# Class-routed MLPs with LayerNorm and per-domain expert adapters over a batch

A Trainium2 kernel in Tile, and a series of changes to it. Each change is traced through the code, then its result is given.

The batch is sorted by class into tiles of four entries, and a table `tab` built by one-hot matmuls gives each tile its batch numbers and expert rows. Tiles pass through a five-stage pipeline in `body`, where one call works on `cur`, `prev`, `back`, `last` and `fin`, so a tile moves one stage per body. TensorE forms products from fp16 high and low halves into PSUM, ScalarE does the Gelu and copies, Vector and GpSimd do splits and statistics, and DMAs bring x and expert rows and scatter the result. Most buffers are pairs chosen by `p % 2`, while `pdT` and `pup` are single. Four unrolled bodies with setup hooks open class S, nested conditional bodies carry each class on, and `turn` drains one class while it starts the next.

## The inputs

The reference program's inputs, by name, type and shape:

~~~text
x: float32 [128, 64, 256]
itok_B_0_2: int32 [128]
itok_B_0_15: int32 [128]
L0_cond_w1_nr: float32 [256, 256]
L0_cond_b1_nr: float32 [256]
L0_cond_w2_nr: float32 [256, 256]
L0_cond_b2_nr: float32 [256]
L0_cond_w1_tsr: float32 [256, 256]
L0_cond_b1_tsr: float32 [256]
L0_cond_w2_tsr: float32 [256, 256]
L0_cond_b2_tsr: float32 [256]
L0_cond_w1_sr: float32 [256, 512]
L0_cond_b1_sr: float32 [512]
L0_cond_w2_sr: float32 [512, 256]
L0_cond_b2_sr: float32 [256]
L0_cond_w3_sr: float32 [256, 256]
L0_cond_b3_sr: float32 [256]
L0_cond_gamma: float32 [256]
L0_cond_beta: float32 [256]
L1_cond_down_W: float32 [64, 256]
L1_cond_down_b: float32 [64]
L1_cond_up_W: float32 [256, 64]
L1_cond_up_b: float32 [256]
L1_cond_expert_W: float32 [16, 64, 64]
L1_cond_expert_b: float32 [16, 64]
L1_cond_domain_emb: float32 [16, 64]
L1_cond_ln_gamma: float32 [256]
L1_cond_ln_beta: float32 [256]
~~~

## The kernel

This version passes the check below.

~~~python
from contextlib import ExitStack
import numpy as np
import concourse.bass as bass
import concourse.bacc as bacc
import concourse.tile as tile
from concourse import mybir
from concourse.bass_utils import run_bass_kernel_spmd
F32 = mybir.dt.float32
F16 = mybir.dt.float16
I32 = mybir.dt.int32
AF = mybir.ActivationFunctionType
ALU = mybir.AluOpType
AX = mybir.AxisListType
ET = mybir.EngineType
PSUM = bass.MemoryType.PSUM
P = 128
B, S, H, A, E = 128, 64, 256, 64, 16
SC = 64.0
EPS = 1e-5
NE = E + 2
LEAD = 4
NMAX = {"S": 32, "N": 34, "T": 32}
BASE = {"S": 0, "N": 32, "T": 66}
NT = 98
SLOTS = 4 * NT
FAR = 1000.0
BIG = 8192.0
YD = H + A
AHEAD = 3
LAST = 100
class Pack:
    def __init__(self, **parts):
        self.at, n = {}, 0
        for k, a in parts.items():
            self.at[k] = (n, a.shape[1:])
            n += int(np.prod(a.shape[1:]))
        self.array = np.ascontiguousarray(
            np.concatenate([a.reshape(a.shape[0], -1) for a in parts.values()], axis=1)
        )
    def view(self, t, k):
        n, shape = self.at[k]
        v = t[:, n : n + int(np.prod(shape))]
        if len(shape) == 2:
            v = v.rearrange("p (a b) -> p a b", a=shape[0])
        return v
def layout(x, itok_B_0_2, itok_B_0_15, **w):
    f = lambda a: np.ascontiguousarray(np.asarray(a))
    w = {k.replace("L0_cond_", "").replace("L1_cond_", ""): f(v) for k, v in w.items()}
    two = lambda a: f(a.reshape(-1, P, a.shape[1]).transpose(1, 0, 2))
    col = lambda a: f(a.reshape(-1, P).T)
    rep = lambda a, n=P: f(np.broadcast_to(a.reshape(1, -1), (n, a.size)))
    r = np.arange(P, dtype=np.float32)
    packs = {
        "ids": Pack(cls=f(itok_B_0_2).reshape(B, 1), dom=f(itok_B_0_15).reshape(B, 1)),
        "pc": Pack(tri=(r[:, None] < r[None, :]).astype(np.float32), bid=r[:, None],
                   ident=np.eye(P, dtype=np.float32)),
        "pd": Pack(dwT=two(w["down_W"].T), gamc=col(w["gamma"]), betc=col(w["beta"]),
                   dwb=np.tile(w["down_b"], 2).reshape(P, 1), b1s=col(w["b1_sr"]), b2s=col(w["b2_sr"]),
                   b1n=col(w["b1_nr"]), b1t=col(w["b1_tsr"]), bocs=col(w["b3_sr"]), bocn=col(w["b2_nr"]),
                   boct=col(w["b2_tsr"])),
        "w1s": Pack(w=two(w["w1_sr"])),
        "wos": Pack(wo=two(w["w3_sr"]), woT=two(w["w3_sr"].T)),
        "w2s": Pack(w=two(w["w2_sr"])),
        "wn": Pack(w1=two(w["w1_nr"]), wo=two(w["w2_nr"]), woT=two(w["w2_nr"].T)),
        "wt": Pack(w1=two(w["w1_tsr"]), wo=two(w["w2_tsr"]), woT=two(w["w2_tsr"].T)),
        "rows": Pack(gam=rep(w["gamma"], 1), lng=rep(w["ln_gamma"], 1), lnb=rep(w["ln_beta"], 1)),
        "brow": Pack(s=rep(w["b3_sr"], 1), n=rep(w["b2_nr"], 1), t=rep(w["b2_tsr"], 1),
                     upb=rep(w["up_b"], 1), beta=rep(w["beta"], 1)),
        "ex": Pack(w=f(np.concatenate([w["expert_W"]] * 2, axis=1).transpose(1, 0, 2))),
        "eb": Pack(b=f(w["expert_b"].T), emb=f(w["domain_emb"].T)),
        "upT": Pack(w=f(np.concatenate([w["up_W"].T, w["up_W"].T], axis=0))),
    }
    arrays = {"xT": f(f(x).reshape(B, S, 2, P).transpose(0, 3, 2, 1)).reshape(B, P, 2 * S)}
    arrays.update({k: p.array for k, p in packs.items()})
    return arrays, packs
class Builder:
    def __init__(self, tc, nc, d, packs, out):
        self.tc, self.nc, self.d, self.packs, self.out = tc, nc, d, packs, out
    def sb(self, name, shape, dt=F32):
        return self.sp.tile(shape, dt, name=name)
    def load(self, name, eng=None, dt=F32, rows=None):
        src = self.d[name]
        n = rows or src.shape[0]
        t = self.sb("i_" + name, [n, src.shape[1]], dt)
        (eng or self.nc.sync).dma_start(t, src.to_broadcast([n, src.shape[1]]) if rows else src)
        pack = self.packs[name]
        return {k: pack.view(t, k) for k in pack.at}
    def build(self):
        tc = self.tc
        with ExitStack() as es:
            es.enter_context(tc.manual_schedule())
            self.sp = es.enter_context(tc.tile_pool(name="sp", bufs=1))
            self.pp = es.enter_context(tc.tile_pool(name="pp", bufs=1, space=PSUM))
            self.y = [self.pp.tile([P, 2, 512], F32, name=f"y{i}") for i in range(2)]
            self.hid = [self.pp.tile([P, 512], F32, name=f"hid{i}") for i in range(2)]
            self.pdT = self.pp.tile([P, 2, P], F32, name="pdT")
            self.pup = self.pp.tile([P, 2, H], F32, name="pup")
            dp = es.enter_context(tc.tile_pool(name="dp", bufs=1, space=bass.MemoryType.DRAM))
            self.utd = dp.tile([NE, P, 2 * H], F16, name="utd")
            self.buffers()
            self.prologue()
            self.cascade()
    def buffers(self):
        t2 = lambda n, s, dt=F32: [self.sb(f"{n}{i}", s, dt) for i in range(2)]
        self.xr = [self.sb(f"xr{i}", [P, 4, 2 * S]) for i in range(AHEAD + 1)]
        self.xfirst = {(c, p): self.sb(f"xf{c}{p}", [P, 4, 2 * S]) for c in "NT" for p in range(AHEAD)}
        self.xh, self.xl = t2("xh", [P, 2, 256], F16), t2("xl", [P, 2, 256], F16)
        self.g, self.gh, self.gl = t2("g", [P, 2, 256]), t2("gh", [P, 2, 256], F16), t2("gl", [P, 2, 256], F16)
        self.s1g = self.sb("s1g", [P, 4, 256])
        self.s1h, self.s1l = self.sb("s1h", [P, 4, 256], F16), self.sb("s1l", [P, 4, 256], F16)
        self.st1, self.st2 = t2("st1", [P, 6]), t2("st2", [P, 6])
        self.v, self.rs, self.nm1 = t2("v", [P, 4]), t2("rs", [P, 4]), t2("nm1", [P, 2])
        self.ds = t2("ds", [P, 2, 2, A])
        self.zt = t2("zt", [P, 2, H])
        self.hg, self.t1, self.t2 = t2("hg", [P, 2, P]), t2("t1", [P, 2, P], F16), t2("t2", [P, 2, P], F16)
        self.u = t2("u", [P, 4, 2 * H], F16)
        self.y2, self.o = t2("y2", [P, 2, H]), t2("o", [P, 2, H])
        self.idx, self.lu = self.sb("idx", [P, LEAD], I32), self.sb("lu", [1, 4], I32)
    def split(self, src, hi, lo, scale=SC, dve=False):
        nc = self.nc
        if dve:
            nc.vector.tensor_scalar(hi, src, scale, None, ALU.mult)
        else:
            nc.scalar.activation(hi, src, AF.Copy, scale=scale)
        nc.vector.scalar_tensor_tensor(lo, src, scale, hi, ALU.mult, ALU.subtract)
    def split_pool(self, src, wide, hi, lo):
        nc = self.nc
        nc.scalar.activation(wide, src, AF.Copy, scale=SC)
        nc.scalar.activation(hi, src, AF.Copy, scale=SC)
        nc.gpsimd.tensor_tensor(lo, wide, hi, ALU.subtract)
    def prologue(self):
        nc, sb = self.nc, self.sb
        V = nc.vector
        ids = self.load("ids", dt=I32)
        pc = self.load("pc", eng=nc.scalar)
        exw = self.load("ex")["w"]
        upT = self.upT = self.load("upT", eng=nc.scalar)["w"]
        pd = self.pd = self.load("pd", eng=nc.scalar)
        w1s = self.load("w1s", eng=nc.scalar)["w"]
        w2s = self.load("w2s", eng=nc.scalar)["w"]
        self.ident, self.bid, self.tri = pc["ident"], pc["bid"], pc["tri"]
        rowS = sb("rowS", [P, 128])
        nc.gpsimd.iota(rowS, [[1, 128]], base=-int(FAR), channel_multiplier=0, allow_small_or_imprecise_dtypes=True)
        self.mhalf = sb("mhalf", [P, 4])
        nc.gpsimd.memset(self.mhalf, -0.5)
        warm = sb("warm", [P, 4])
        nc.scalar.activation(warm, self.mhalf, AF.Gelu)
        self.ut = sb("ut", [P, NE, 2 * H], F16)
        nc.gpsimd.memset(self.ut[A:P, :, H : 2 * H], 0.0)
        row = sb("row", [P, SLOTS])
        nc.gpsimd.iota(row, [[1, SLOTS]], base=0, channel_multiplier=0, allow_small_or_imprecise_dtypes=True)
        ones = sb("ones", [P, P])
        nc.gpsimd.memset(ones, 1.0)
        avg = sb("avg", [P, P])
        nc.gpsimd.memset(avg, 1.0 / H)
        base = sb("base", [P, 4])
        nc.gpsimd.memset(base[:, 0:1], 0.0)
        nc.gpsimd.memset(base[:, 1:2], 4.0 * BASE["N"])
        nc.gpsimd.memset(base[:, 2:3], 4.0 * BASE["T"])
        self.one16 = sb("one16", [P, P], F16)
        nc.gpsimd.memset(self.one16, 1.0)
        for i in range(2):
            nc.gpsimd.memset(self.t1[i][A:P], 1.0)
        m = sb("m", [P, 4])
        V.tensor_scalar(m[:, 0:1], ids["cls"], 2, None, ALU.is_equal)
        bid16 = sb("bid16", [P, 1], F16)
        V.tensor_copy(bid16, self.bid)
        pr, pr2 = self.hid
        nc.tensor.matmul(pr[:, 0:1], self.tri, m[:, 0:1], start=True, stop=True)
        dS = sb("dS", [P, 1])
        V.scalar_tensor_tensor(dS, m[:, 0:1], -FAR, pr[:, 0:1], ALU.mult, ALU.add)
        oh = sb("oh", [P, SLOTS], F16)
        V.tensor_scalar(oh[:, 0:128], rowS, dS, None, ALU.is_equal)
        nc.tensor.matmul(pr2[0:1, 0:128], bid16, oh[:, 0:128], start=True, stop=True)
        self.tx = sb("tx", [1, 128], I32)
        V.tensor_copy(self.tx, pr2[0:1, 0:128])
        for p in range(AHEAD):
            self.fetch_x("S", p, self.values(self.tx[:, 4 * p : 4 * p + 4], B - 1))
            if p == 0:
                self.late_wos = self.load("wos")
        self.eb = self.load("eb")
        self.brow = self.sb("brow", [33, 5 * H])
        nc.sync.dma_start(self.brow, self.d["brow"].to_broadcast([33, 5 * H]))
        rk, ms = sb("rk", [P, 8]), sb("ms", [P, 1])
        ti, ti2 = sb("ti", [P, 4], I32), sb("ti2", [P, 4], I32)
        tf = self.tf = sb("tf", [P, 4])
        cnt = sb("cnt", [P, 3])
        cnti = self.cnti = sb("cnti", [P, 6], I32)
        dest, ev = sb("dest", [P, 1]), sb("ev", [P, 4])
        ev16 = sb("ev16", [P, 1], F16)
        dg = sb("dg", [P, 2, A])
        dgc = self.dgc = sb("dgc", [P, 2, A])
        pdt = self.pdT.rearrange("p a b -> p (a b)")
        b32 = sb("b32", [P, P], F16)
        self.idh, self.idl = sb("idh", [P, 2, P + A], F16), sb("idl", [P, 2, A], F16)
        def ranks():
            nc.tensor.matmul(pr[:, 0:4], self.tri, m, start=True, stop=True)
            nc.tensor.matmul(pr[:, 4:8], ones, m, start=True, stop=True)
        def average():
            for k in range(2):
                nc.tensor.matmul(pdt[:, 0:A], avg, dg[:, k], start=(k == 0), stop=(k == 1))
        ts, tt = V.tensor_scalar, V.tensor_tensor
        steps = [
            lambda: ts(m[:, 1:2], ids["cls"], 0, None, ALU.is_equal),
            lambda: ts(m[:, 2:3], ids["cls"], 1, None, ALU.is_equal),
            lambda: ts(ev[:, 0:1], ids["dom"], -1.0, float(E), ALU.max, ALU.min),
            lambda: V.tensor_reduce(ms, m[:, 0:3], AX.X, ALU.add),
            lambda: ts(ev[:, 1:2], ev[:, 0:1], -1.0, E + 1.0, ALU.is_equal, ALU.mult),
            lambda: ts(m[:, 3:4], ms, -1.0, 1.0, ALU.mult, ALU.add),
            ranks,
            lambda: ts(ev[:, 2:3], ev[:, 0:1], float(E), None, ALU.is_equal),
            lambda: ts(b32, self.bid.to_broadcast([P, P]), 32.0, -BIG, ALU.mult, ALU.add),
            lambda: tt(ev[:, 3:4], ev[:, 1:2], ev[:, 2:3], ALU.add),
            lambda: V.tensor_copy(rk, pr[:, 0:8]),
            lambda: tt(ev16, ev[:, 3:4], ev[:, 0:1], ALU.add),
            lambda: ts(ti, rk[:, 4:8], 3.0, None, ALU.add),
            lambda: tt(base[:, 0:3], base[:, 0:3], rk[:, 0:3], ALU.add),
            lambda: ts(ti2, ti, 2, None, ALU.arith_shift_right),
        ]
        steps2 = [
            lambda: V.tensor_copy(tf, ti2),
            lambda: ts(dg[:, 0], pd["dwT"][:, 0], pd["gamc"][:, 0:1], None, ALU.mult),
            lambda: ts(base[:, 3:4], tf[:, 1:2], 4.0, 4.0 * BASE["N"], ALU.mult, ALU.add),
            lambda: (ts(dg[:, 1], pd["dwT"][:, 1], pd["gamc"][:, 1:2], None, ALU.mult), average()),
            lambda: tt(base[:, 3:4], base[:, 3:4], rk[:, 3:4], ALU.add),
            lambda: V.tensor_copy(cnt, tf[:, 0:3]),
            lambda: tt(base, base, m, ALU.mult),
            lambda: tt(cnt[:, 1:2], tf[:, 1:2], tf[:, 3:4], ALU.add),
            lambda: V.tensor_reduce(dest, base, AX.X, ALU.add),
            lambda: ts(cnti[:, 0:3], cnt, float(LEAD), None, ALU.max),
            lambda: ts(oh, row, dest, None, ALU.is_equal),
            lambda: ts(cnti[:, 3:6], cnti[:, 0:3], 1, None, ALU.bitwise_and),
        ]
        for f in steps:
            f()
        ew = self.ew = sb("ew", [P, E, A], F16)
        nc.scalar.activation(ew, exw, AF.Copy, scale=SC)
        V.scalar_tensor_tensor(ew[A:P], exw[A:P], SC, ew[A:P], ALU.mult, ALU.subtract)
        self.uh, self.ul = sb("uh", [P, H], F16), sb("ul", [P, H], F16)
        self.split(upT, self.uh, self.ul)
        w1h, w1l = sb("w1sh", [P, 2, 2 * H], F16), sb("w1sl", [P, 2, 2 * H], F16)
        for k in range(2):
            self.split(w1s[:, k], w1h[:, k], w1l[:, k])
        self.W = {"S1": (w1h, w1l)}
        self.b1s, self.b2s, self.b1t = pd["b1s"], pd["b2s"], pd["b1t"]
        w2h, w2l = sb("w2sh", [P, 4, H], F16), sb("w2sl", [P, 4, H], F16)
        wide = sb("wide", [P, 4, H])
        self.expert_products(range(0, 3))
        for i in range(2):
            sl = slice(2 * i, 2 * i + 2)
            self.split_pool(w2s[:, sl], wide[:, sl], w2h[:, sl], w2l[:, sl])
            if i == 0:
                self.xsplit("S", 0)
        self.W["S2"] = (w2h, w2l)
        for f in steps2:
            f()
        nc.gpsimd.tensor_scalar(self.idh[:, 0, 0:P], self.ident, SC, None, ALU.mult)
        nc.gpsimd.tensor_scalar(self.idh[:, 1, A : A + P], self.ident, SC, None, ALU.mult)
        self.expert_splits(0)
        for k in range(2):
            tt(dgc[:, k], dg[:, k], pdt[:, 0:A], ALU.subtract)
        self.dest_ready = (row, oh, ev16, b32, bid16)
        self.expert_splits(1)
    def tables(self):
        nc, sb, V = self.nc, self.sb, self.nc.vector
        row, oh, ev16, b32, bid16 = self.dest_ready
        p1 = self.pup.rearrange("p a b -> p (a b)")
        nc.tensor.matmul(p1[0:1, 0:SLOTS], bid16, oh, start=True, stop=True)
        self.tab = sb("tab", [1, NT + 1, 8], I32)
        nc.gpsimd.memset(self.tab[:, NT - AHEAD :, 0:4], 0)
        nc.gpsimd.memset(self.tab[:, 0, 4:8], 0)
        V.tensor_copy(self.tab[:, 0 : NT - AHEAD, 0:4],
                      p1[0:1, 4 * AHEAD : SLOTS].rearrange("o (t j) -> o t j", j=4))
        nc.tensor.matmul(p1[0:1, 0:SLOTS], ev16, oh, start=True, stop=True)
        V.tensor_copy(self.tab[:, 1:, 4:8], p1[0:1, 0:SLOTS].rearrange("o (t j) -> o t j", j=4))
    def store_rows(self):
        nc, sb, V = self.nc, self.sb, self.nc.vector
        row, oh, ev16, b32, bid16 = self.dest_ready
        p1 = self.pup.rearrange("p a b -> p (a b)")
        nc.tensor.matmul(p1[:, 0:SLOTS], b32, oh, start=True, stop=True)
        r = sb("r32", [P, 1])
        for j in range(4):
            nc.gpsimd.iota(r[32 * j : 32 * j + 32], [[0, 1]], base=int(BIG), channel_multiplier=1,
                           allow_small_or_imprecise_dtypes=True)
        self.sidx = sb("sidx", [P, NT], I32)
        for j in range(4):
            s = slice(32 * j, 32 * j + 32)
            V.tensor_scalar(self.sidx[s], p1[s, 0:SLOTS].rearrange("p (t j) -> p t j", j=4)[:, :, j], r[s], None, ALU.add)
    def prep_out(self, c, wo, woT):
        nc, sb = self.nc, self.sb
        pdt = self.pup.rearrange("p a b -> p (a b)")
        pb = pdt[:, P : P + A]
        for m in range(2):
            for k in range(2):
                nc.tensor.matmul(
                    pdt[:, m * A : (m + 1) * A], woT[:, k, m * P : (m + 1) * P], self.dgc[:, k],
                    start=(k == 0), stop=(k == 1),
                )
        boc = self.pd["boc" + c]
        for k in range(2):
            nc.tensor.matmul(
                pb[0:33], boc[:, k : k + 1].to_broadcast([P, 33]), self.dgc[:, k], start=(k == 0), stop=(k == 1),
            )
        wd, br = sb(f"wd{c}", [P, 2, A]), sb(f"br{c}", [33, YD])
        nc.vector.tensor_copy(wd, pdt[:, 0 : 2 * A].rearrange("p (m a) -> p m a", m=2))
        nc.vector.tensor_copy(br[:, P : P + A], pb[0:33])
        h, l = sb(f"wo{c}h", [P, 2, YD], F16), sb(f"wo{c}l", [P, 2, YD], F16)
        for s, o in ((slice(0, P), slice(0, P)), (slice(P, H), slice(P + A, YD))):
            self.split(wo[:, :, s], h[:, :, o], l[:, :, o], dve=True)
        self.split(wd, h[:, :, P : P + A], l[:, :, P : P + A], dve=True)
        self.W[c.upper() + "o"] = (h, l)
        n = "snt".index(c) * H
        nc.gpsimd.tensor_copy(br[:, 0:P], self.brow[:, n : n + P])
        nc.gpsimd.tensor_copy(br[:, P + A : YD], self.brow[:, n + P : n + H])
        bh, bl = sb(f"bh{c}", [33, YD], F16), sb(f"bl{c}", [33, YD], F16)
        self.split(br, bh, bl, dve=True)
        bias = sb(f"bias{c}", [P, YD], F16)
        nc.gpsimd.memset(bias, 0.0)
        nc.vector.tensor_copy(bias[0:1], bh[0:1])
        nc.vector.tensor_copy(bias[32:33], bl[32:33])
        self.W[c.upper() + "b"] = bias
    def prep_first(self, c, w):
        h, l = self.sb(f"w1{c}h", [P, 2, H], F16), self.sb(f"w1{c}l", [P, 2, H], F16)
        self.split(w, h, l)
        self.W[c.upper() + "1"] = (h, l)
    def factors(self):
        nc, V, row = self.nc, self.nc.vector, self.dest_ready[0]
        nn = NMAX["N"]
        nf = self.sb("nf", [P, nn])
        V.tensor_scalar(nf, row[:, 0:nn], self.tf[:, 1:2], None, ALU.is_lt)
        self.bn = self.sb("bn", [P, 2, nn])
        for k in range(2):
            V.tensor_scalar(self.bn[:, k], nf, self.pd["b1n"][:, k : k + 1], None, ALU.mult)
        self.sn = self.sb("sn", [P, nn])
        V.tensor_scalar(self.sn, nf, 1.0 / SC, None, ALU.mult)
    def expert_ps(self, i):
        return self.y[i // 2 % 2][:, i % 2].rearrange("p (e f) -> p e f", e=2)
    def expert_products(self, todo):
        nc, ew = self.nc, self.ew
        for i in todo:
            for j in range(2):
                w = ew[:, 2 * i + j]
                o = self.expert_ps(i)[:, j]
                for h in (0, A):
                    nc.tensor.matmul(o[h : h + A], w, self.uh, start=True, stop=False, tile_position=(0, h))
                for h in (0, A):
                    nc.tensor.matmul(o[h : h + A], w[0:A], self.ul[0:A], start=False, stop=True, tile_position=(0, h))
    def expert_splits(self, i):
        nc, ut = self.nc, self.ut
        s = slice(2 * i, 2 * i + 2)
        if i < E // 2:
            src, scale = self.expert_ps(i), 1.0 / SC
        else:
            src, scale = self.upT.unsqueeze(1).to_broadcast([P, 2, H]), SC
        nc.scalar.activation(ut[:, s, 0:H], src, AF.Copy, scale=scale)
        nc.vector.scalar_tensor_tensor(
            ut[0:A, s, H : 2 * H], src[0:A], scale, ut[0:A, s, 0:H], ALU.mult, ALU.subtract)
    def expert_bias(self):
        nc, sb, V, ut = self.nc, self.sb, self.nc.vector, self.ut
        bt = sb("bt", [A, NE])
        exb, emb = self.eb["b"], self.eb["emb"]
        V.tensor_tensor(bt[:, 0:E], exb, emb, ALU.add)
        V.tensor_copy(bt[:, E : E + 1], emb[:, 0:1])
        V.tensor_copy(bt[:, E + 1 : NE], emb[:, E - 1 : E])
        ub, bb = sb("ub", [NE, H]), sb("bb", [NE, H])
        V.tensor_tensor(ub, self.brow[0:NE, 3 * H : 4 * H], self.brow[0:NE, 4 * H : 5 * H], ALU.add)
        ps = self.pup[0:NE, 0]
        nc.tensor.matmul(ps, bt, self.upT[0:A], start=True, stop=True)
        V.tensor_tensor(bb, ps, ub, ALU.add)
        bbh, bbl = sb("bbh", [NE, H], F16), sb("bbl", [NE, H], F16)
        self.split(bb, bbh, bbl)
        nc.sync.dma_start(ut[A : A + 1, :, H : 2 * H], bbh)
        nc.sync.dma_start(ut[A + 1 : A + 2, :, H : 2 * H], bbl)
    def down_bias(self):
        nc, sb, V = self.nc, self.sb, self.nc.vector
        dw2 = sb("dw2", [P, 2, 2, A])
        for j in range(2):
            V.tensor_copy(dw2[:, :, j], self.pd["dwT"])
        pdt = self.pdT.rearrange("p a b -> p (a b)")
        for k in range(2):
            nc.tensor.matmul(
                pdt[:, 0:1], dw2[:, k].rearrange("p a b -> p (a b)"), self.pd["betc"][:, k : k + 1],
                start=(k == 0), stop=(k == 1),
            )
        self.db = sb("db", [P, 1])
        V.tensor_tensor(self.db, pdt[:, 0:1], self.pd["dwb"], ALU.add)
    def read_counts(self):
        _, v = self.nc.values_load_multi_w_load_instructions(
            self.cnti[0:1, 0:6], min_val=0, max_val=max(NMAX.values()),
            skip_runtime_bounds_check_because="tile counts of at most 34",
        )
        self.counts = {
            c: self.nc.s_assert_within(n, LEAD, NMAX[c], skip_runtime_bounds_check_because="at least LEAD, see above")
            for c, n in zip("SNT", v[0:3])
        }
        self.odd = dict(zip("SNT", v[3:6]))
    def values(self, ap, hi, eng=ET.SP):
        _, v = self.nc.values_load_multi_w_load_instructions(
            ap, engines=[eng], min_val=0, max_val=hi,
            skip_runtime_bounds_check_because="batch numbers and expert rows worked out above",
        )
        return v
    def xbuf(self, c, p):
        return self.xfirst.get((c, p), self.xr[p % (AHEAD + 1)])
    def fetch_x(self, c, p, v, which=range(4), eng=None):
        dst = self.xbuf(c, p)
        for j, n in zip(which, v):
            (eng or self.nc.sync).dma_start(dst[:, j], self.d["xT"][bass.ds(n, 1)].rearrange("o p f -> p (o f)"))
    def fetch_first(self, c, p):
        self.fetch_x(c, p, self.values(self.tab[:, BASE[c] + p - AHEAD, 0:4], B - 1))
    def fetch(self, c, p):
        v = self.values(self.tab[:, BASE[c] + p], B - 1)
        if p + AHEAD < NMAX[c]:
            self.fetch_x(c, p + AHEAD, v[0:4])
        return v[4:8]
    def fetch_u(self, c, p, v):
        for j in range(4):
            e = self.nc.s_assert_within(v[j], 0, NE - 1, skip_runtime_bounds_check_because="rows worked out above")
            if c == "S" and p < 2:
                src = self.ut[:, bass.ds(e, 1)].rearrange("p o f -> p (o f)")
            else:
                src = self.utd[bass.ds(e, 1)].rearrange("o p f -> p (o f)")
            self.nc.sync.dma_start(self.u[p % 2][:, j], src)
    def xsplit(self, c, p):
        if p >= NMAX[c]:
            return
        nc = self.nc
        src = self.xbuf(c, p).rearrange("p j (k t) -> p k j t", k=2)
        h = self.xh[p % 2].rearrange("p k (j t) -> p k j t", j=4)
        l = self.xl[p % 2].rearrange("p k (j t) -> p k j t", j=4)
        nc.scalar.activation(h, src, AF.Copy)
        nc.gpsimd.tensor_tensor(l, src, h, ALU.subtract)
    def mm3(self, out, w, m, rhs, nk):
        nc = self.nc
        (wh, wl), (rh, rl) = w, rhs
        n = 0
        for k in range(nk):
            for a, b in ((wh, rh), (wl, rh), (wh, rl)):
                nc.tensor.matmul(out, a[:, k, m * P : (m + 1) * P], b[:, k], start=(n == 0), stop=(n == 3 * nk - 1))
                n += 1
    def L1(self, c, p):
        nc = self.nc
        x = (self.xh[p % 2], self.xl[p % 2])
        for m in range(4 if c == "S" else 2):
            ps = self.hid[m % 2][:, 0:256]
            self.mm3(ps, self.W[c + "1"], m, x, 2)
            if c == "S":
                nc.scalar.activation(self.s1g[:, m], ps, AF.Gelu, bias=self.b1s[:, m : m + 1], scale=1.0 / SC)
                self.hl(self.s1g[:, m], self.s1h[:, m], self.s1l[:, m])
            elif c == "T":
                nc.scalar.activation(self.g[p % 2][:, m], ps, AF.Gelu, bias=self.b1t[:, m : m + 1], scale=1.0 / SC)
            else:
                nc.scalar.activation(
                    self.g[p % 2][:, m], ps, AF.Gelu, bias=self.bn[:, m, p : p + 1], scale=self.sn[:, p : p + 1])
    def hl(self, g, h, l):
        self.nc.scalar.activation(h, g, AF.Copy)
        self.nc.gpsimd.tensor_tensor(l, g, h, ALU.subtract)
    def ghi(self, p):
        self.nc.scalar.activation(self.gh[p % 2], self.g[p % 2], AF.Copy)
    def glo(self, p):
        self.nc.gpsimd.tensor_tensor(self.gl[p % 2], self.g[p % 2], self.gh[p % 2], ALU.subtract)
    def L2(self, p):
        nc = self.nc
        for m in range(2):
            ps = self.hid[m % 2][:, 0:256]
            self.mm3(ps, self.W["S2"], m, (self.s1h, self.s1l), 4)
            nc.scalar.activation(self.g[p % 2][:, m], ps, AF.Gelu, bias=self.b2s[:, m : m + 1], scale=1.0 / SC)
        self.ghi(p)
    def X(self, c, p):
        nc = self.nc
        xh, xl = self.xh[p % 2], self.xl[p % 2]
        for par in range(2):
            y = self.y[p % 2][:, par]
            nc.tensor.matmul(y[:, 0:YD], self.one16, self.W[c + "b"], start=True, stop=False)
            for k in range(2):
                s = slice(0, P + A) if k == 0 else slice(P, YD)
                nc.tensor.matmul(y[:, s], xh[:, k, par::2], self.idh[:, k], start=False, stop=False)
                nc.tensor.matmul(y[:, P : P + A], xh[:, k, par::2], self.idl[:, k], start=False, stop=False)
                nc.tensor.matmul(y[:, s], xl[:, k, par::2], self.idh[:, k], start=False, stop=False)
    def G(self, c, p):
        nc = self.nc
        wh, wl = self.W[c + "o"]
        gh, gl = self.gh[p % 2], self.gl[p % 2]
        for par in range(2):
            y = self.y[p % 2][:, par, 0:YD]
            n = 0
            for k in range(2):
                for a, b in ((gh, wh), (gh, wl), (gl, wh)):
                    nc.tensor.matmul(y, a[:, k, par::2], b[:, k], start=False, stop=(n == 5))
                    n += 1
    def yv(self, p):
        y = self.y[p % 2][:, :, 0 : 2 * (P + A)].rearrange("p e (s c) -> p e s c", s=2)
        return y[:, :, :, 0:P]
    def stats1(self, p):
        V = self.nc.vector
        V.bn_stats(self.st1[p % 2], self.yv(p).rearrange("p e s c -> p s c e"))
    def var1(self, p):
        V = self.nc.vector
        V.tensor_scalar(self.v[p % 2][:, 0:2], self.st1[p % 2][:, 2::3], 1.0 / (H * SC * SC), EPS, ALU.mult, ALU.add)
    def pow(self, back, fin):
        a, b = 0 if back else 2, 4 if fin else 2
        p = (back or fin)[1] % 2
        self.nc.gpsimd.tensor_tensor(self.rs[p][:, a:b], self.v[p][:, a:b], self.mhalf[:, a:b], ALU.pow)
    def nmean1(self, p):
        self.nc.vector.scalar_tensor_tensor(
            self.nm1[p % 2], self.st1[p % 2][:, 1::3], -1.0, self.rs[p % 2][:, 0:2], ALU.mult, ALU.mult)
    def dscale(self, p):
        for par in range(2):
            self.nc.scalar.activation(
                self.ds[p % 2][:, par], self.y[p % 2][:, par, P : P + A].unsqueeze(1).to_broadcast([P, 2, A]),
                AF.Copy, scale=self.rs[p % 2][:, par : par + 1],
            )
    def norm1(self, p):
        for par in range(2):
            self.nc.scalar.activation(
                self.zt[p % 2][:, par].rearrange("p (s c) -> p s c", s=2), self.yv(p)[:, par], AF.Identity,
                bias=self.nm1[p % 2][:, par : par + 1], scale=self.rs[p % 2][:, par : par + 1],
            )
    def dT(self, p):
        for par in range(2):
            self.nc.tensor.transpose(
                self.pdT[:, par], self.ds[p % 2][:, par].rearrange("p a b -> p (a b)"), self.ident)
    def dgelu(self, p):
        nc, t2, g = self.nc, self.t2[p % 2], self.hg[p % 2]
        nc.scalar.activation(g, self.pdT, AF.Gelu, bias=self.db, scale=1.0 / SC)
        nc.scalar.activation(t2, g, AF.Copy)
    def dlo(self, p):
        V, t1, t2, g = self.nc.vector, self.t1[p % 2], self.t2[p % 2], self.hg[p % 2]
        V.tensor_tensor(t2[A:P], g[A:P], t2[A:P], ALU.subtract)
        V.tensor_copy(t1[0:A], t2[0:A])
    def up(self, p):
        nc = self.nc
        t1, t2, u = self.t1[p % 2], self.t2[p % 2], self.u[p % 2]
        for par in range(2):
            for n in range(2):
                for j in range(4):
                    s = slice(32 * j, 32 * j + 32)
                    o = self.pup[s, par]
                    if n == 0:
                        nc.tensor.matmul(o, t2[:, par, s], u[:, j, 0:H], start=True, stop=False, tile_position=(0, 32 * j))
                    else:
                        nc.tensor.matmul(
                            o, t1[0 : A + 2, par, s], u[0 : A + 2, j, H : 2 * H], start=False, stop=True,
                            tile_position=(0, 32 * j),
                        )
    def scaled(self, p):
        z, g = self.zt[p % 2], self.gam
        self.nc.vector.tensor_tensor(z[:, :, 0:192], z[:, :, 0:192], g[:, 0:192].unsqueeze(1).to_broadcast([P, 2, 192]), ALU.mult)
        self.nc.gpsimd.tensor_tensor(z[:, :, 192:], z[:, :, 192:], g[:, 192:].unsqueeze(1).to_broadcast([P, 2, 64]), ALU.mult)
    def second(self, p):
        self.nc.vector.tensor_tensor(self.y2[p % 2], self.zt[p % 2], self.pup, ALU.add)
    def stats2(self, p):
        V = self.nc.vector
        V.bn_stats(self.st2[p % 2], self.y2[p % 2].rearrange("p e c -> p c e"))
    def var2(self, p):
        V = self.nc.vector
        V.tensor_scalar(self.v[p % 2][:, 2:4], self.st2[p % 2][:, 2::3], 1.0 / H, SC * SC * EPS, ALU.mult, ALU.add)
    def norm2(self, p):
        V = self.nc.vector
        o, y2, st = self.o[p % 2], self.y2[p % 2], self.st2[p % 2]
        for par in range(2):
            V.scalar_tensor_tensor(
                y2[:, par], y2[:, par], st[:, 3 * par + 1 : 3 * par + 2], self.lng, ALU.subtract, ALU.mult)
        for par in range(2):
            V.scalar_tensor_tensor(
                o[:, par], y2[:, par], self.rs[p % 2][:, 2 + par : 3 + par], self.lnb, ALU.mult, ALU.add)
    def store(self, c, p):
        if p >= LAST:
            k = self.tail.index(p)
            idx = self.idx[:, k : k + 1]
        else:
            idx = self.sidx[:, BASE[c] + p : BASE[c] + p + 1]
        self.nc.gpsimd.indirect_dma_start(
            out=self.out.rearrange("b (r e) f -> (b r) (e f)", e=2),
            out_offset=bass.IndirectOffsetOnAxis(ap=idx, axis=0),
            in_=self.o[p % 2].rearrange("p e f -> p (e f)"), in_offset=None,
            bounds_check=B * 32 - 1, oob_is_err=False,
        )
    def body(self, cur, prev=None, back=None, last=None, fin=None, at={}):
        v = None
        S = cur and cur[0] == "S"
        first = cur == ("S", 0)
        if cur and not first:
            v = self.fetch(*cur)
        parts = []
        add = lambda name, cond, f, *a: parts.append((name, f, a) if cond else (name, None, a))
        cp, pp, bp, lp, fp = [t and t[1] for t in (cur, prev, back, last, fin)]
        early = cur == ("S", 1)
        next_ = (cur[0], cp + 1) if cur else ()
        add("dgelu", last, self.dgelu, lp)
        add("pow", back or fin, self.pow, back, fin)
        add("early", early, self.L1, *(cur or ()))
        add("X", prev, self.X, *(prev or ()))
        add("dlo", last, self.dlo, lp)
        add("scaled", last, self.scaled, lp)
        if not S:
            add("xsplit", cur, self.xsplit, *next_)
        if not S:
            add("dscale", back, self.dscale, bp)
            add("nmean1", back, self.nmean1, bp)
        add("L1", cur and not early, self.L1, *(cur or ()))
        if S:
            add("dscale", back, self.dscale, bp)
            add("nmean1", back, self.nmean1, bp)
        add("up", last, self.up, lp)
        add("norm2", fin, self.norm2, fp)
        if not S:
            add("ghi", cur, self.ghi, cp)
        add("norm1", back, self.norm1, bp)
        add("store", fin, self.store, *(fin or ()))
        if not S:
            add("glo", cur, self.glo, cp)
        add("G", prev, self.G, *(prev or ()))
        add("dT", back, self.dT, bp)
        add("second", last, self.second, lp)
        if last:
            add("stats2", last, self.stats2, lp)
        add("stats1", prev, self.stats1, pp)
        add("var2", last, self.var2, lp)
        add("var1", prev, self.var1, pp)
        if S:
            add("xsplit", cur, self.xsplit, *next_)
            add("L2", cur, self.L2, cp)
            add("glo", cur, self.glo, cp)
        if first:
            at = dict(at, fetch=lambda: self.fetch(*cur))
        for name, f, a in parts:
            if f:
                f(*a)
            if name in at:
                at[name]()
        if "fetch" in at:
            at["fetch"]()
        if prev:
            self.fetch_u(*prev, v if cur and cur[0] == prev[0] else self.values(self.lu, NE - 1))
        if early:
            self.nc.sync.dma_start(self.utd.rearrange("e p f -> p e f"), self.ut)
    def cascade(self):
        tc, nc = self.tc, self.nc
        before = None
        for c in "SNT":
            if before is None:
                self.opening()
            else:
                self.turn(before, c)
            with ExitStack() as es:
                for p in range(LEAD, NMAX[c]):
                    es.enter_context(tc.If(self.counts[c] > p))
                    self.body(*[(c, p - i) for i in range(5)])
            before = c
        self.turn(before, None)
    def opening(self):
        nc = self.nc
        first = lambda c, p: lambda: self.fetch_first(c, p)
        def splits(*todo):
            for i in todo:
                self.expert_splits(i)
        def zero_mid():
            self.expert_products(range(3, 6))
            self.tables()
            self.expert_bias()
            splits(2, 3)
            self.split(self.dgc[:, 0], self.idh[:, 0, P : P + A], self.idl[:, 0], dve=True)
            self.split(self.dgc[:, 1], self.idh[:, 1, 0:A], self.idl[:, 1], dve=True)
        def zero_end():
            self.expert_products(range(6, 8))
            self.prep_out("s", self.late_wos["wo"], self.late_wos["woT"])
        def one_early():
            splits(4, 5)
        def one_mid():
            splits(6, 7, 8)
            self.down_bias()
        def loads():
            self.wn = self.load("wn")
            rows = self.load("rows", rows=P)
            self.gam, self.lng, self.lnb = rows["gam"], rows["lng"], rows["lnb"]
            for p in range(AHEAD):
                self.fetch_first("N", p)
            self.wt = self.load("wt")
            self.fetch_first("T", 0)
        def one():
            self.store_rows()
            self.factors()
        def two():
            self.prep_first("n", self.wn["w1"])
            self.prep_out("n", self.wn["wo"], self.wn["woT"])
        def three():
            self.prep_first("t", self.wt["w1"])
            self.prep_out("t", self.wt["wo"], self.wt["woT"])
            self.read_counts()
        s = lambda p: ("S", p) if p >= 0 else None
        plan = (
            {"L1": zero_mid, "L2": zero_end},
            {"early": one_early, "G": one_mid, "L2": one, "fetch": loads},
            {"L2": two, "fetch": lambda: self.fetch_first("T", 1)},
            {"L2": three, "fetch": lambda: self.fetch_first("T", 2)},
        )
        for p, at in enumerate(plan):
            self.body(*[s(p - i) for i in range(5)], at=at)
    def turn(self, a, c):
        nc = self.nc
        at = lambda p: (c, p) if c and p >= 0 else None
        with self.tc.If(self.odd[a] == 1) as odd:
            self.leave(a, LAST + 4)
            self.body(None, *[(a, LAST + 4 - i) for i in range(4)])
            if c:
                self.xsplit(c, 0)
            for p in range(LEAD if c else 3):
                self.body(*self.line(a, LAST + 4, c, p, True))
        with odd.Else():
            self.leave(a, LAST + 5)
            if c:
                self.xsplit(c, 0)
            for p in range(LEAD):
                self.body(*self.line(a, LAST + 5, c, p, False))
    def line(self, a, L, c, p, gap):
        out = []
        for i in range(5):
            q = p - i
            if q >= 0:
                out.append((c, q) if c else None)
            else:
                q += 1 if gap else 0
                out.append((a, L + 1 + q) if q < 0 and L + 1 + q > L - 4 else None)
        return out
    def leave(self, a, L):
        n = self.counts[a]
        self.tail = [L - 3, L - 2, L - 1, L]
        self.nc.vector.tensor_copy(self.lu, self.tab[:, bass.ds(n + BASE[a], 1), 4:8].rearrange("o t j -> o (t j)"))
        self.nc.vector.tensor_copy(self.idx, self.sidx[:, bass.ds(n + (BASE[a] - LEAD), LEAD)])
def kernel(**inputs):
    arrays, packs = layout(**inputs)
    nc = bacc.Bacc("TRN2", target_bir_lowering=False, num_devices=1)
    d = {
        k: nc.dram_tensor(f"in_{k}", a.shape, mybir.dt.from_np(a.dtype), kind="ExternalInput").ap()
        for k, a in arrays.items()
    }
    out = nc.dram_tensor("out_0_dram", (B, S, H), F32, kind="ExternalOutput").ap()
    with tile.TileContext(nc) as tc:
        Builder(tc, nc, d, packs, out).build()
    r = run_bass_kernel_spmd(nc, [{f"in_{k}": a for k, a in arrays.items()}], core_ids=[0])
    return r.results[0]["out_0_dram"]
~~~

## The check

Each version is built for the chip and then run in the instruction-level simulator with its race detector on. The run must end, and the outputs must be finite and agree with the reference within bounds. A version can fail by a data race (a PSUM bank conflict among them), a semaphore race, a deadlock, NaN or inf, wrong values, a read of memory that it has not written, or a refusal by the build. The simulator fills memory that was never written with NaN and refuses most reads of bytes that still belong to an earlier tile. Tile gives a tile its slot at its first write; tiles of one tag take their slots in the order in which the code first writes them, while other ready work may be reordered; a deadlock over slots is found when the kernel is built.

## Change 1, to the kernel above

~~~diff
--- before.py
+++ after.py
@@ -288,7 +288,7 @@
             V.tensor_scalar(self.sidx[s], p1[s, 0:SLOTS].rearrange("p (t j) -> p t j", j=4)[:, :, j], r[s], None, ALU.add)
     def prep_out(self, c, wo, woT):
         nc, sb = self.nc, self.sb
-        pdt = self.pup.rearrange("p a b -> p (a b)")
+        pdt = self.pdT.rearrange("p a b -> p (a b)")
         pb = pdt[:, P : P + A]
         for m in range(2):
             for k in range(2):
@@ -409,10 +409,13 @@
     def fetch_first(self, c, p):
         self.fetch_x(c, p, self.values(self.tab[:, BASE[c] + p - AHEAD, 0:4], B - 1))
     def fetch(self, c, p):
-        v = self.values(self.tab[:, BASE[c] + p], B - 1)
+        t = BASE[c] + p
+        v = self.values(self.tab[:, t, 2:8], B - 1)
         if p + AHEAD < NMAX[c]:
-            self.fetch_x(c, p + AHEAD, v[0:4])
-        return v[4:8]
+            self.fetch_x(c, p + AHEAD, v[0:2], range(2, 4))
+            w = self.values(self.tab[:, t, 0:2], B - 1, ET.Activation)
+            self.fetch_x(c, p + AHEAD, w, range(0, 2), self.nc.scalar)
+        return v[2:6]
     def fetch_u(self, c, p, v):
         for j in range(4):
             e = self.nc.s_assert_within(v[j], 0, NE - 1, skip_runtime_bounds_check_because="rows worked out above")
@@ -494,8 +497,6 @@
     def stats1(self, p):
         V = self.nc.vector
         V.bn_stats(self.st1[p % 2], self.yv(p).rearrange("p e s c -> p s c e"))
-    def var1(self, p):
-        V = self.nc.vector
         V.tensor_scalar(self.v[p % 2][:, 0:2], self.st1[p % 2][:, 2::3], 1.0 / (H * SC * SC), EPS, ALU.mult, ALU.add)
     def pow(self, back, fin):
         a, b = 0 if back else 2, 4 if fin else 2
@@ -521,13 +522,14 @@
             self.nc.tensor.transpose(
                 self.pdT[:, par], self.ds[p % 2][:, par].rearrange("p a b -> p (a b)"), self.ident)
     def dgelu(self, p):
-        nc, t2, g = self.nc, self.t2[p % 2], self.hg[p % 2]
-        nc.scalar.activation(g, self.pdT, AF.Gelu, bias=self.db, scale=1.0 / SC)
-        nc.scalar.activation(t2, g, AF.Copy)
+        nc = self.nc
+        nc.scalar.activation(self.hg[p % 2], self.pdT, AF.Gelu, bias=self.db, scale=1.0 / SC)
+        nc.scalar.activation(self.t2[p % 2], self.hg[p % 2], AF.Copy)
     def dlo(self, p):
-        V, t1, t2, g = self.nc.vector, self.t1[p % 2], self.t2[p % 2], self.hg[p % 2]
-        V.tensor_tensor(t2[A:P], g[A:P], t2[A:P], ALU.subtract)
-        V.tensor_copy(t1[0:A], t2[0:A])
+        t2, g = self.t2[p % 2], self.hg[p % 2]
+        self.nc.gpsimd.tensor_tensor(t2[A:P], g[A:P], t2[A:P], ALU.subtract)
+    def dhi(self, p):
+        self.nc.vector.tensor_copy(self.t1[p % 2][0:A], self.t2[p % 2][0:A])
     def up(self, p):
         nc = self.nc
         t1, t2, u = self.t1[p % 2], self.t2[p % 2], self.u[p % 2]
@@ -544,16 +546,13 @@
                             tile_position=(0, 32 * j),
                         )
     def scaled(self, p):
-        z, g = self.zt[p % 2], self.gam
-        self.nc.vector.tensor_tensor(z[:, :, 0:192], z[:, :, 0:192], g[:, 0:192].unsqueeze(1).to_broadcast([P, 2, 192]), ALU.mult)
-        self.nc.gpsimd.tensor_tensor(z[:, :, 192:], z[:, :, 192:], g[:, 192:].unsqueeze(1).to_broadcast([P, 2, 64]), ALU.mult)
+        z = self.zt[p % 2]
+        self.nc.vector.tensor_tensor(z, z, self.gam.unsqueeze(1).to_broadcast([P, 2, H]), ALU.mult)
     def second(self, p):
         self.nc.vector.tensor_tensor(self.y2[p % 2], self.zt[p % 2], self.pup, ALU.add)
     def stats2(self, p):
         V = self.nc.vector
         V.bn_stats(self.st2[p % 2], self.y2[p % 2].rearrange("p e c -> p c e"))
-    def var2(self, p):
-        V = self.nc.vector
         V.tensor_scalar(self.v[p % 2][:, 2:4], self.st2[p % 2][:, 2::3], 1.0 / H, SC * SC * EPS, ALU.mult, ALU.add)
     def norm2(self, p):
         V = self.nc.vector
@@ -591,17 +590,14 @@
         add("pow", back or fin, self.pow, back, fin)
         add("early", early, self.L1, *(cur or ()))
         add("X", prev, self.X, *(prev or ()))
+        add("scaled", last, self.scaled, lp)
         add("dlo", last, self.dlo, lp)
-        add("scaled", last, self.scaled, lp)
+        add("dhi", last, self.dhi, lp)
         if not S:
             add("xsplit", cur, self.xsplit, *next_)
-        if not S:
-            add("dscale", back, self.dscale, bp)
-            add("nmean1", back, self.nmean1, bp)
+        add("dscale", back, self.dscale, bp)
+        add("nmean1", back, self.nmean1, bp)
         add("L1", cur and not early, self.L1, *(cur or ()))
-        if S:
-            add("dscale", back, self.dscale, bp)
-            add("nmean1", back, self.nmean1, bp)
         add("up", last, self.up, lp)
         add("norm2", fin, self.norm2, fp)
         if not S:
@@ -613,11 +609,8 @@
         add("G", prev, self.G, *(prev or ()))
         add("dT", back, self.dT, bp)
         add("second", last, self.second, lp)
-        if last:
-            add("stats2", last, self.stats2, lp)
+        add("stats2", last, self.stats2, lp)
         add("stats1", prev, self.stats1, pp)
-        add("var2", last, self.var2, lp)
-        add("var1", prev, self.var1, pp)
         if S:
             add("xsplit", cur, self.xsplit, *next_)
             add("L2", cur, self.L2, cp)
~~~

The change moves prep_out's products from pup to pdT, splits fetch's x loads between the SP and Activation queues, folds var1 and var2 into the stats functions, puts dlo on GpSimd and scaled wholly on Vector. Two things are to be checked: whether fetch's two index reads of tab fill all four slots correctly, and whether pdT still holds dT's transposes when dgelu reads them.

A row of `tab` has batch numbers in columns 0 to 3 and expert rows in 4 to 7. `self.values(self.tab[:, t, 2:8], B - 1)` returns six values: `v[0:2]` are columns 2 and 3 for `range(2, 4)`, and `v[2:6]` are columns 4 to 7. `w` reads columns 0 and 1 for `range(0, 2)`. Each of the four slots gets its own column once, so this place holds.

In the third opening body ("S", 0) is `back`, and `dT` writes both halves of `pdT`. `L2` stands later in that body, and its hook `two` calls `prep_out("n", ...)`, whose matmuls now write `pdT`: columns 0 to 127 on all partitions, 128 to 191 on partitions 0 to 32. Each group opens with `start=(k == 0)`, which overwrites (the Trainium skill, "PSUM — Partial Sum Buffer").

The next body begins with `dgelu` for ("S", 0), which reads weight products in place of transposes. That body then runs `dT` for ("S", 1) and `prep_out("t", ...)` in hook `three`. The adapter input of two tiles is spoiled.

Verdict: it gives wrong values.

Result: the version gave wrong values.

~~~text
output 0 (128, 64, 256): relative error 2.021e-02 (under 2e-2 is asked for); farthest at (23, 16, 171): 0.2238057553768158 for 0.9444072842597961
~~~

## Change 2, to the kernel above

~~~diff
--- before.py
+++ after.py
@@ -483,11 +483,9 @@
         gh, gl = self.gh[p % 2], self.gl[p % 2]
         for par in range(2):
             y = self.y[p % 2][:, par, 0:YD]
-            n = 0
-            for k in range(2):
-                for a, b in ((gh, wh), (gh, wl), (gl, wh)):
-                    nc.tensor.matmul(y, a[:, k, par::2], b[:, k], start=False, stop=(n == 5))
-                    n += 1
+            order = [(gh, b, k) for k in range(2) for b in (wh, wl)] + [(gl, wh, k) for k in range(2)]
+            for n, (a, b, k) in enumerate(order):
+                nc.tensor.matmul(y, a[:, k, par::2], b[:, k], start=False, stop=(n == 5))
     def yv(self, p):
         y = self.y[p % 2][:, :, 0 : 2 * (P + A)].rearrange("p e (s c) -> p e s c", s=2)
         return y[:, :, :, 0:P]
@@ -585,7 +583,7 @@
         parts = []
         add = lambda name, cond, f, *a: parts.append((name, f, a) if cond else (name, None, a))
         cp, pp, bp, lp, fp = [t and t[1] for t in (cur, prev, back, last, fin)]
-        early = cur == ("S", 1)
+        early = cur in (("S", 1), ("S", 2))
         next_ = (cur[0], cp + 1) if cur else ()
         add("dgelu", last, self.dgelu, lp)
         add("pow", back or fin, self.pow, back, fin)
@@ -633,8 +631,8 @@
             at["fetch"]()
         if prev:
             self.fetch_u(*prev, v if cur and cur[0] == prev[0] else self.values(self.lu, NE - 1))
-        if early:
-            self.nc.sync.dma_start(self.utd.rearrange("e p f -> p e f"), self.ut)
+        if "end" in at:
+            at["end"]()
     def cascade(self):
         tc, nc = self.tc, self.nc
         before = None
~~~

The change reorders G's six products, gives ("S", 2) the early L1 as well, and replaces body's copy of ut to utd with an "end" hook taken from at. Two things are to be checked: whether xh and xl hold tile 2's split when the early L1 reads them, and whether utd is written before fetch_u reads it for tiles from 2 on.

Body ("S", 1) queues `xsplit` for ("S", 2), which writes `xh[0]` and `xl[0]` after `X` for ("S", 0) has read them in the same body. Body ("S", 2) queues the early `L1` before its own `xsplit`, which targets index 1. `L1` reads index 2 % 2 = 0, so it finds tile 2's split. The earlier `s1h` and `s1l` were last read by `L2` of the previous body. `G` still issues six products and stops on `n == 5`. The first place holds.

`self.utd` is a DRAM tile, and its copy from `ut` now depends on `if "end" in at:`. The four dictionaries of `plan` have the keys "L1", "L2", "early", "G" and "fetch", and the calls in `cascade` and `turn` use the default `at={}`. The branch is taken in no body.

`fetch_u` uses `ut` only for `c == "S" and p < 2`. In the fourth body `prev` is ("S", 2), so its DMAs read rows of `utd`, each 128 by 512 elements, all unwritten and filled with NaN.

Verdict: it produces NaN or inf.

Result: the version produced NaN or inf.

~~~text
NonfiniteError: utd_71 has 65536 nan elements, 100%
~~~

## Change 3, to the kernel above

~~~diff
--- before.py
+++ after.py
@@ -629,12 +629,17 @@
                 f(*a)
             if name in at:
                 at[name]()
-        if "fetch" in at:
-            at["fetch"]()
-        if prev:
-            self.fetch_u(*prev, v if cur and cur[0] == prev[0] else self.values(self.lu, NE - 1))
-        if early:
-            self.nc.sync.dma_start(self.utd.rearrange("e p f -> p e f"), self.ut)
+        if first:
+            self.v0 = self.fetch(*cur)
+        elif cur:
+            if "fetch" in at:
+                at["fetch"]()
+            if early:
+                self.fetch_u("S", 0, self.v0)
+            self.fetch_u(*cur, v)
+            if early:
+                nc = self.nc
+                nc.sync.dma_start(self.utd.rearrange("e p f -> p e f"), self.ut)
     def cascade(self):
         tc, nc = self.tc, self.nc
         before = None
@@ -726,7 +731,6 @@
     def leave(self, a, L):
         n = self.counts[a]
         self.tail = [L - 3, L - 2, L - 1, L]
-        self.nc.vector.tensor_copy(self.lu, self.tab[:, bass.ds(n + BASE[a], 1), 4:8].rearrange("o t j -> o (t j)"))
         self.nc.vector.tensor_copy(self.idx, self.sidx[:, bass.ds(n + (BASE[a] - LEAD), LEAD)])
 def kernel(**inputs):
     arrays, packs = layout(**inputs)
~~~

The change makes body call fetch_u for cur instead of prev, holds tile 0's expert values in self.v0 until the second body, and drops the lu copy from leave. Two things are to be checked: whether columns 4:8 of the tab row that fetch reads belong to the tile passed to fetch_u, and whether each u buffer keeps its tile's rows until up has read them.

`V.tensor_copy(self.tab[:, 1:, 4:8], ...)` stores expert rows one row down, and row 0 of those columns is set to 0. Row `BASE[c] + p`, which `fetch` reads for `cur`, therefore carries in columns 4:8 the experts of tile p-1. `self.fetch_u(*cur, v)` loads them as tile p's, and `self.v0` gives ("S", 0) four zeros. The columns belong to the preceding tile, so the first place fails.

Except for ("S", 0), whose rows come one body later, `fetch_u` fills `u[p % 2]` at the end of the body whose `cur` is p. `up` reads that buffer when p is `last`, three bodies later. Two bodies later `fetch_u` for p+2 writes the same buffer. The third opening body ends by loading ("S", 2) into `u[0]`, and the fourth body's `up` for ("S", 0) reads `u[0]`. The second place fails too.

The column shift is met first, since it spoils each load; the overwrite follows two bodies on. Together they give `up` for a tile p whose class has a tile p+2 what row p+2 holds, the experts of tile p+1.

Verdict: it gives wrong values.

Result: the version gave wrong values.

~~~text
output 0 (128, 64, 256): relative error 6.584e-01 (under 2e-2 is asked for); farthest at (15, 32, 236): -2.5554003715515137 for 1.5918562412261963
~~~

## Change 4, to the kernel above

~~~diff
--- before.py
+++ after.py
@@ -409,10 +409,13 @@
     def fetch_first(self, c, p):
         self.fetch_x(c, p, self.values(self.tab[:, BASE[c] + p - AHEAD, 0:4], B - 1))
     def fetch(self, c, p):
-        v = self.values(self.tab[:, BASE[c] + p], B - 1)
+        t = BASE[c] + p
+        v = self.values(self.tab[:, t, 2:8], B - 1)
         if p + AHEAD < NMAX[c]:
-            self.fetch_x(c, p + AHEAD, v[0:4])
-        return v[4:8]
+            self.fetch_x(c, p + AHEAD, v[0:2], range(2, 4))
+            w = self.values(self.tab[:, t, 0:2], B - 1, ET.Activation)
+            self.fetch_x(c, p + AHEAD, w, range(0, 2), self.nc.scalar)
+        return v[2:6]
     def fetch_u(self, c, p, v):
         for j in range(4):
             e = self.nc.s_assert_within(v[j], 0, NE - 1, skip_runtime_bounds_check_because="rows worked out above")
@@ -494,8 +497,6 @@
     def stats1(self, p):
         V = self.nc.vector
         V.bn_stats(self.st1[p % 2], self.yv(p).rearrange("p e s c -> p s c e"))
-    def var1(self, p):
-        V = self.nc.vector
         V.tensor_scalar(self.v[p % 2][:, 0:2], self.st1[p % 2][:, 2::3], 1.0 / (H * SC * SC), EPS, ALU.mult, ALU.add)
     def pow(self, back, fin):
         a, b = 0 if back else 2, 4 if fin else 2
@@ -521,13 +522,14 @@
             self.nc.tensor.transpose(
                 self.pdT[:, par], self.ds[p % 2][:, par].rearrange("p a b -> p (a b)"), self.ident)
     def dgelu(self, p):
-        nc, t2, g = self.nc, self.t2[p % 2], self.hg[p % 2]
-        nc.scalar.activation(g, self.pdT, AF.Gelu, bias=self.db, scale=1.0 / SC)
-        nc.scalar.activation(t2, g, AF.Copy)
+        nc = self.nc
+        nc.scalar.activation(self.hg[p % 2], self.pdT, AF.Gelu, bias=self.db, scale=1.0 / SC)
+        nc.scalar.activation(self.t2[p % 2], self.hg[p % 2], AF.Copy)
     def dlo(self, p):
-        V, t1, t2, g = self.nc.vector, self.t1[p % 2], self.t2[p % 2], self.hg[p % 2]
-        V.tensor_tensor(t2[A:P], g[A:P], t2[A:P], ALU.subtract)
-        V.tensor_copy(t1[0:A], t2[0:A])
+        t2, g = self.t2[p % 2], self.hg[p % 2]
+        self.nc.gpsimd.tensor_tensor(t2[A:P], g[A:P], t2[A:P], ALU.subtract)
+    def dhi(self, p):
+        self.nc.vector.tensor_copy(self.t1[p % 2][0:A], self.t2[p % 2][0:A])
     def up(self, p):
         nc = self.nc
         t1, t2, u = self.t1[p % 2], self.t2[p % 2], self.u[p % 2]
@@ -552,8 +554,6 @@
     def stats2(self, p):
         V = self.nc.vector
         V.bn_stats(self.st2[p % 2], self.y2[p % 2].rearrange("p e c -> p c e"))
-    def var2(self, p):
-        V = self.nc.vector
         V.tensor_scalar(self.v[p % 2][:, 2:4], self.st2[p % 2][:, 2::3], 1.0 / H, SC * SC * EPS, ALU.mult, ALU.add)
     def norm2(self, p):
         V = self.nc.vector
@@ -591,17 +591,14 @@
         add("pow", back or fin, self.pow, back, fin)
         add("early", early, self.L1, *(cur or ()))
         add("X", prev, self.X, *(prev or ()))
+        add("scaled", last, self.scaled, lp)
         add("dlo", last, self.dlo, lp)
-        add("scaled", last, self.scaled, lp)
+        add("dhi", last, self.dhi, lp)
         if not S:
             add("xsplit", cur, self.xsplit, *next_)
-        if not S:
-            add("dscale", back, self.dscale, bp)
-            add("nmean1", back, self.nmean1, bp)
+        add("dscale", back, self.dscale, bp)
+        add("nmean1", back, self.nmean1, bp)
         add("L1", cur and not early, self.L1, *(cur or ()))
-        if S:
-            add("dscale", back, self.dscale, bp)
-            add("nmean1", back, self.nmean1, bp)
         add("up", last, self.up, lp)
         add("norm2", fin, self.norm2, fp)
         if not S:
@@ -613,11 +610,8 @@
         add("G", prev, self.G, *(prev or ()))
         add("dT", back, self.dT, bp)
         add("second", last, self.second, lp)
-        if last:
-            add("stats2", last, self.stats2, lp)
+        add("stats2", last, self.stats2, lp)
         add("stats1", prev, self.stats1, pp)
-        add("var2", last, self.var2, lp)
-        add("var1", prev, self.var1, pp)
         if S:
             add("xsplit", cur, self.xsplit, *next_)
             add("L2", cur, self.L2, cp)
~~~

The change splits fetch's x loads between the SP and Activation queues, folds var1 and var2 into the stats functions, divides dlo into a GpSimd dlo and a Vector dhi, and moves dscale and nmean1 ahead of L1 for S. Two things are to be checked: whether fetch pairs every tab column with its x slot and expert value, and whether t1 and t2 are complete before up reads them.

`fetch` reads columns 2 to 7 of row t on SP: `v[0:2]` are batch numbers 2 and 3, sent to `range(2, 4)`, and `v[2:6]` are the four expert rows. On the Activation queue `w` holds columns 0 and 1 for `range(0, 2)`. The four loads fill disjoint slots `dst[:, j]`. Where tile p+3 lands in `xr[(p + 3) % 4]`, the split of the tile that held that buffer stands in the prologue or an earlier body, and the tracked accesses to the buffer keep the loads behind it. The pairing holds.

`dgelu` writes `hg` and all 128 partitions of `t2` on ScalarE. `dlo` rewrites `t2[A:P]` on GpSimd, with every operand in SBUF, while `dhi` copies `t2[0:A]` into `t1[0:A]`. These halves are disjoint. The prologue's memset gave `t1[A:P]` the value 1.0, and `up` reads `t1[0 : A + 2]`. Both parts stand before `up`, and the tracked accesses to `t1` and `t2` make it wait for them.

`stats1` and `stats2` now write `v[:, 0:2]` and `v[:, 2:4]` one body before `pow` reads them. `dscale` and `nmean1` stand after `pow` in their body, so `rs` is ready.

Verdict: it passes the check.

Result: the version passed the check.

## Change 5, on top of change 4

~~~diff
--- before.py
+++ after.py
@@ -546,9 +546,8 @@
                             tile_position=(0, 32 * j),
                         )
     def scaled(self, p):
-        z, g = self.zt[p % 2], self.gam
-        self.nc.vector.tensor_tensor(z[:, :, 0:192], z[:, :, 0:192], g[:, 0:192].unsqueeze(1).to_broadcast([P, 2, 192]), ALU.mult)
-        self.nc.gpsimd.tensor_tensor(z[:, :, 192:], z[:, :, 192:], g[:, 192:].unsqueeze(1).to_broadcast([P, 2, 64]), ALU.mult)
+        z = self.zt[p % 2]
+        self.nc.vector.tensor_tensor(z, z, self.gam.unsqueeze(1).to_broadcast([P, 2, H]), ALU.mult)
     def second(self, p):
         self.nc.vector.tensor_tensor(self.y2[p % 2], self.zt[p % 2], self.pup, ALU.add)
     def stats2(self, p):
~~~

The change replaces scaled's two multiplies, 192 columns on Vector and 64 on GpSimd, with one in-place Vector multiply over all of zt. Two things are to be checked: whether the broadcast of gam to [P, 2, H] gives every column of zt the same factor as the two slices did, and whether the multiply falls after norm1's write of zt and before second's read.

`gam` is a view of 256 columns, loaded with `rows=P`, so every partition holds the same row. `self.gam.unsqueeze(1).to_broadcast([P, 2, H])` repeats it over the two positions of `zt`, and column h of either position meets `gam[:, h]`. The replaced slices 0:192 and 192: covered 192 + 64 = 256 columns with that same pairing. The factors are equal. Input and output share one access pattern, so each fp32 element is rewritten in its own place.

Tile p is `back` in body p+2, where `norm1` writes `zt[p % 2]` on ScalarE. In body p+3 it is `last`: `scaled` stands before `up`, and `second` after it. That body's `norm1` handles tile p+1 in the other buffer, and tile p+2 reuses this one only in body p+4. The order holds.

`scaled` and `second` both run on Vector, where a read after a write needs a semaphore (the Trainium skill, "VectorE: DVE Perf Modes"); the tracked accesses to `zt` supply it. `stats2` still writes `v[:, 2:4]` for `pow`.

Verdict: it passes the check.

Result: the version passed the check.
